# A change to a kernel

A Trainium2 kernel in raw Bass. Each change is traced through the code before it is run; then its result is given, and at the end why.

## The inputs

From the reference program:

~~~python
kernel_name = 'mk_decoder_postln_d2_seqx_r4_184c0b'
~~~

The reference program's inputs, by name, type and shape:

~~~text
x: float32 [1, 2048, 256]
ctx_768: float32 [1, 1601, 192]
L0_attn_conv_w: float32 [256, 1, 3, 3]
L0_attn_pe_w: float32 [256, 256]
L0_attn_qkv_w: float32 [768, 256]
L0_attn_out_w: float32 [256, 256]
L0_xattn_w_q: float32 [256, 1024]
L0_xattn_w_k: float32 [192, 1024]
L0_xattn_w_v: float32 [192, 1024]
L0_xattn_w_out: float32 [1024, 256]
L0_xattn_b_out: float32 [256]
L0_ffn_norm_weight: float32 [256]
L0_ffn_router_weight: float32 [16, 256]
L0_ffn_router_bias: float32 [16]
L0_ffn_fc1_weight: float32 [16, 1024, 256]
L0_ffn_fc1_bias: float32 [16, 1024]
L0_ffn_fc2_weight: float32 [16, 256, 1024]
L0_ffn_fc2_bias: float32 [16, 256]
L1_attn_wq: float32 [256, 2, 128]
L1_attn_wk: float32 [256, 2, 128]
L1_attn_wv: float32 [256, 2, 128]
L1_attn_wo: float32 [2, 128, 256]
L1_xattn_w_q: float32 [256, 256]
L1_xattn_b_q: float32 [256]
L1_xattn_w_k: float32 [192, 256]
L1_xattn_b_k: float32 [256]
L1_xattn_w_v: float32 [192, 256]
L1_xattn_b_v: float32 [256]
L1_xattn_w_o: float32 [256, 256]
L1_xattn_b_o: float32 [256]
L1_ffn_routing_token: float32 [256]
L1_ffn_gamma_light: float32 [256]
L1_ffn_w1_light: float32 [256, 128]
L1_ffn_b1_light: float32 [128]
L1_ffn_w2_light: float32 [128, 256]
L1_ffn_b2_light: float32 [256]
L1_ffn_gamma_heavy: float32 [256]
L1_ffn_w1_heavy: float32 [256, 1024]
L1_ffn_b1_heavy: float32 [1024]
L1_ffn_w2_heavy: float32 [1024, 256]
L1_ffn_b2_heavy: float32 [256]
~~~

## The kernel

This version passes the check below. Parts that the changes do not touch are left out, as marked.

~~~python
import concourse.bass as bass
import numpy as np
from concourse import mybir
from contextlib import ExitStack
F32 = mybir.dt.float32
BF16 = mybir.dt.bfloat16
F32R = mybir.dt.float32r
U32 = mybir.dt.uint32
ALU = mybir.AluOpType
ACT = mybir.ActivationFunctionType
AX = mybir.AxisListType
P = 128
T = 2048
D = 256
NT = T // P
DJ = D // P
# ... lines 17 to 19 left out
NC_ = (CTX + P - 1) // P
LAST = CTX - (NC_ - 1) * P
QG = 512
LN_EPS = 1e-5
BIG = 1e30
class Seq:
    def __init__(self, eng, sem):
        self.eng, self.sem, self.n = eng, sem, 0
    def __call__(self, ins):
        self.n += 1
        ins.then_inc(self.sem, 1)
        self.eng.wait_ge(self.sem, self.n)
FIRST = 64
def ge(eng, sem, value):
    eng.wait_ge(sem, value + FIRST)
# ... lines 35 to 40 left out
class Mem:
    def __init__(self, nc, ctx, sems):
        self.nc, self.ctx, self.sems = nc, ctx, sems
    def sb(self, name, shape, dt=F32):
        return self.ctx.enter_context(self.nc.sbuf_tensor(name, shape, dt))
    def ps(self, name, shape, dt=F32):
        return self.ctx.enter_context(self.nc.psum_tensor(name, shape, dt))
    def sem(self, name):
        self.sems.append(self.nc.alloc_semaphore(name=name))
        return self.sems[-1]
def l0_attention_heads(nc, A, G, sems):
    H, HD = 16, 16
    with ExitStack() as ctx:
        m = Mem(nc, ctx, sems)
        o_nat = G.o_nat
        qT = m.sb("qT", [P, 16, T], BF16)
        kT = m.sb("kT", [P, 8, T], BF16)
        v1 = m.sb("v1", [P, NT, 16, HD + 1], BF16)
        qp = m.sb("qp", [P, DJ, T], BF16)
# ... lines 60 to 69 stand in the diff
                    a, spot = c % 8 // 4, 4 * (c // 8) + c % 4
                    queue.dma_start(kT[64 * a:64 * a + HD, spot, cols], kp[mine, c // 8, cols]).then_inc(sem, 16)
        first, rest = slice(0, 512), slice(512, T)
        with ExitStack() as c1:
            m1 = Mem(nc, c1, sems)
            xp = m1.sb("xp", [P, DJ, T + 2])
# ... lines 76 to 102 stand in the diff
            with nc.Block() as block:
                @block.sync
                def _(sp):
                    x_in = A["xT"].rearrange("(j p) t -> p j t", p=P)
                    sp.dma_start(xp[:, :, 1:515], x_in[:, :, 0:514]).then_inc(s_in, 16)
                    sp.dma_start(cw[:, :, :], A["conv"].rearrange("(j p) k -> p j k", p=P)).then_inc(s_cw, 16)
# ... lines 109 to 119 stand in the diff
                    nc.gpsimd.memset(xp[:, :, T + 1:T + 2], 0.0).then_inc(s_edge, 1)
                    nc.gpsimd.memset(v1[:, :, :, HD:HD + 1], 1.0).then_inc(s_one, 1)
                    for c in range(16):
                        nc.gpsimd.memset(qT[:, c, :].bitcast(F32), 0.0).then_inc(s_zero, 1)
                    for c in range(8):
                        nc.gpsimd.memset(kT[:, c, :].bitcast(F32), 0.0).then_inc(s_zero, 1)
                    identities(nc, pool, G, s_set)
                @block.vector
# ... lines 128 to 139 stand in the diff
                                ins.then_inc(s_tap if i == 1 else s_conv, 1)
                    def embed(n):
                        dve.wait_ge(s_conv, 2 * n + 2)
                        for j in range(DJ):
                            dve.wait_ge(s_full, place["xs", n, j] + 1)
                            nc.vector.tensor_tensor(xs[:, j, n * 512:(n + 1) * 512], bank(("xs", n, j))[:, :],
                                                    xc[:, j, n * 512:(n + 1) * 512], ALU.add).then_inc(s_xs, 1)
                    def keys(n):
                        for j in range(DJ):
                            dve.wait_ge(s_full, place["k", n, j] + 1)
                            nc.vector.tensor_copy(kp[:, j, n * 512:(n + 1) * 512],
                                                  bank(("k", n, j))[:, :]).then_inc(s_k, 1)
                    dve.wait_ge(s_edge, 2)
                    dve.wait_ge(s_cw, 16)
                    dve.wait_ge(s_in, 16)
                    conv(0)
                    dve.wait_ge(s_in2, 16)
                    conv(1)
                    embed(0)
                    conv(2)
                    embed(1)
                    conv(3)
                    keys(0)
                    embed(2)
                    keys(1)
# ... lines 165 to 175 stand in the diff
                    for unit in order:
                        x, n, j = unit
                        wait_bank(pe_, unit)
                        if x == "xs":
                            pe_.wait_ge(s_conv, 2 * n + 2)
                        else:
                            pe_.wait_ge(s_xs, 2 * n + 2 if x != "v" else 8)
                        for k in range(DJ):
                            if x == "v":
                                mm = nc.tensor.matmul(bank(unit)[:, 0:D], xs[:, k, n * P:(n + 1) * P],
                                                      wqkv[:, k, 2 * D:3 * D], start=(k == 0), stop=(k == 1))
                                continue
                            w0 = j * P + (D if x == "k" else 0)
                            w = pe[:, k, w0:w0 + P] if x == "xs" else wqkv[:, k, w0:w0 + P]
                            src = xc if x == "xs" else xs
                            mm = nc.tensor.matmul(bank(unit)[:, :], w, src[:, k, n * 512:(n + 1) * 512],
                                                  start=(k == 0), stop=(k == 1))
# ... lines 193 to 208 stand in the diff
            NU = 4
            rows = [m2.sb(f"rows{i}", [P, T], BF16) for i in range(NU)]
            prT = [m2.sb(f"prT{i}", [P, 16, P], BF16) for i in range(NU)]
            mx = [m2.sb(f"mx{i}", [P, 2], BF16) for i in range(NU)]
            mb = [m2.sb(f"mb{i}", [P, 1]) for i in range(NU)]
            sb_ = [m2.sb(f"sums{i}", [P, 2], BF16) for i in range(2)]
# ... lines 215 to 221 stand in the diff
            def run(eng, step):
                for n in range(2 * NU):
                    step(n, n % NU)
                with eng.Fori(2, NS // NU - 1) as b:
                    for u in range(NU):
                        step(b * NU + u, u)
                for n in range(NS - NU, NS):
                    step(n, n % NU)
            with nc.Block() as block:
                @block.sync
                def _(sp):
                    sp.wait_ge(s_q, 8)
# ... lines 234 to 239 stand in the diff
                    def head(n):
                        return slice(n // 16 * P, n // 16 * P + P)
                    def scores(n, half):
                        if n == 64 and half == 0:
                            pe_.wait_ge(s_rest, 48 * 16)
                        if n >= 1:
                            pe_.wait_ge(s_rd, 2 * (n - 1) + half + 1)
                        for a in range(2):
                            rows_a = slice(64 * a, 64 * a + 64)
                            mm = nc.tensor.matmul(pS[half][:, a * 512:(a + 1) * 512], qT[rows_a, n % 16, head(n)],
                                                  kT[rows_a, 4 * half:4 * half + 4, head(n)], start=True, stop=True)
                        mm.then_inc(s_sc, 1)
                    def transposes(n, u, half):
                        pe_.wait_ge(s_df, 2 * n + half + 1)
                        if n >= 1:
                            pe_.wait_ge(s_ex, 2 * (n - 1) + half + 1)
                        for k in range(8):
                            kt = half * 8 + k
# ... lines 258 to 268 stand in the diff
                        if part == 1:
                            mm.then_inc(s_o, 1)
                    def step(n, u):
                        for half in range(2):
                            if n + 3 < NS:
                                scores(n + 3, half)
                            transposes(n, u, half)
# ... lines 276 to 282 stand in the diff
                    for n in range(NS):
                        step(n, n % NU)
                    for n in (NS - 2, NS - 1):
                        for part in range(2):
                            values(n, n % NU, part)
                @block.vector
                def _(dve):
                    def rounded(n, u, half):
                        wait(dve, s_tp, 2 * (n - NU) + 2, n - NU)
                        dve.wait_ge(s_sc, 2 * n + half + 1)
                        nc.vector.tensor_scalar(rows[u][:, half * 1024:(half + 1) * 1024], pS[half][:, :],
                                                1.0, None, ALU.mult, ALU.max,
# ... lines 295 to 298 left out
                    def sums(n, b):
                        dve.wait_ge(s_o, n + 2)
                        nc.vector.tensor_copy(sb_[b][:, :], pO[b][:, :, HD]).then_inc(s_sum, 2)
# ... lines 302 to 304 left out
                    def quotients(n, b):
                        dve.wait_ge(s_rc, n + 2)
                        nc.vector.tensor_tensor(o_nat[:, bass.ds(n % 16, 2), bass.ds((n // 16) * HD, HD)],
                                                pO[b][:, :, 0:HD],
                                                rs[b][:, :].unsqueeze(2).to_broadcast([P, 2, HD]), ALU.mult)\
                            .then_inc(s_oc, 2)
                    def step(n, u):
                        first = isinstance(n, int) and n == 0
                        outputs = u % 2 == 1 and (not isinstance(n, int) or n >= 7)
                        b = (u - 7) % NU // 2
                        if outputs:
                            sums(n - 7, b)
                        rounded(n, u, 0)
                        if not first:
                            maximum(n - 1, (u - 1) % NU)
                        if outputs:
                            recip(n - 7, b)
                        rounded(n, u, 1)
                        if outputs:
                            quotients(n - 7, b)
                    run(dve, step)
                    maximum(NS - 1, NU - 1)
                    for n in (NS - 6, NS - 4, NS - 2):
                        for part in (sums, recip, quotients):
                            part(n, n % NU // 2)
                @block.gpsimd
                def _(pool):
                    def step(n, u):
                        pool.wait_ge(s_mx, n + 1)
                        pool.sem_inc(s_go, 1)
                        for half in range(2):
                            r = rows[u][:, half * 1024:(half + 1) * 1024]
                            nc.gpsimd.tensor_scalar(r, r, -1.0, mb[u][:, 0:1], ALU.mult, ALU.add).then_inc(s_df, 1)
                    run(pool, step)
                @block.scalar
                def _(act):
                    def step(n, u):
                        wait(act, s_o, n - NU + 1, n - NU)
                        for half in range(2):
# ... lines 344 to 350 stand in the diff
def setup(nc, m, G, sems):
    G.ident = m.sb("ident", [P, P])
    G.ident_b = m.sb("ident_b", [P, P], BF16)
    G.ones = m.sb("ones", [P, P])
    G.ones_b = m.sb("ones_b", [P, P], BF16)
    G.scratch = m.sb("scratch", [P, 1])
def identities(nc, pool, G, s_set):
    nc.gpsimd.memset(G.ident[:, :], 0.0).then_inc(s_set, 1)
    nc.gpsimd.memset(G.ones[:, :], 1.0).then_inc(s_set, 1)
    nc.gpsimd.memset(G.ones_b[:, :], 1.0).then_inc(s_set, 1)
# ... lines 361 to 366 left out
def l0_attention_out(nc, A, G, sems):
    with ExitStack() as ctx:
# ... lines 369 to 374 left out
        pX = [m.ps(f"pX{i}", [P, 2 * P], BF16) for i in range(2)]
        pY = [m.ps(f"pY{i}", [P, 2, D]) for i in range(2)]
        pZ = [m.ps(f"pZ{i}", [P, 2, D]) for i in range(2)]
        pV = [m.ps(f"p0pV{i}", [P, 512]) for i in range(2)]
# ... lines 379 to 383 left out
        with nc.Block() as block:
# ... lines 385 to 390 left out
            def _(pe_):
                def values(t):
                    for a in range(2):
                        if t >= 1:
                            pe_.wait_ge(s_vc, 2 * t - 1 + a)
                        for j in range(2):
                            mm = nc.tensor.matmul(pV[a][:, :], G.ctxT[:, j, t * P:(t + 1) * P],
# ... lines 398 to 409 left out
                def transposes(c):
                    for b in range(2):
                        if c >= 1:
                            pe_.wait_ge(s_zc, 2 * c - 1 + b)
                        for i in range(2):
                            t = 4 * c + 2 * b + i
                            pe_.wait_ge(s_nm, t + 1)
                            for j in range(DJ):
                                mm = nc.tensor.transpose(pZ[b][:, j, i * P:(i + 1) * P],
                                                         G.xN[:, t, j * P:(j + 1) * P], G.ident[:, :])
# ... lines 420 to 446 left out
            def _(act):
                def values(t):
                    for a in range(2):
                        act.wait_ge(s_v, 2 * t + a + 1)
                        nc.scalar.activation(G.v_all[:, t, a * 512:(a + 1) * 512], pV[a][:, :], ACT.Copy)\
# ... lines 452 to 456 left out
                def transposed(c):
                    for b in range(2):
                        t = 4 * c + 2 * b
                        act.wait_ge(s_z, 2 * c + b + 1)
                        nc.scalar.activation(G.xT[:, :, t * P:(t + 2) * P], pZ[b][:, :, :], ACT.Copy).then_inc(s_zc, 1)
                for c in range(0, 16, 2):
                    act.wait_ge(s_t, c + 1)
                    nc.scalar.activation(oT_rc[:, :, c, :], pX[0][:, :].rearrange("p (j n) -> p j n", j=DJ), ACT.Copy)\
# ... lines 465 to 481 left out
            def _(dve):
                def statistics(c):
                    for b in range(2):
                        t = 4 * c + 2 * b
                        both = G.xN[:, t:t + 2, :]
# ... lines 487 to 489 left out
                        for i in range(2):
                            nc.vector.bn_stats(st[:, t + i, :], G.xN[:, t + i, :]).then_inc(s_st, 1)
                            dve.wait_ge(s_st, t + i + 1)
                            nc.vector.bn_aggr(mv[:, t + i, :], st[:, t + i, :]).then_inc(s_mv, 1)
                def normalised(c):
# ... lines 495 to 498 left out
                    for t in range(4 * c, 4 * c + 4):
                        nc.vector.tensor_scalar(G.xN[:, t, :], G.xN[:, t, :], mv[:, t, 0:1], rstd[:, t:t + 1],
                                                ALU.subtract, ALU.mult).then_inc(s_nm, 1)
# ... lines 502 to 515 left out
def l0_cross_heads(nc, A, G, sems):
    H, HD = 16, 64
# ... lines 518 to 520 left out
    STEPS = GROUPS * NK
# ... lines 522 to 531 left out
        before = done(g, kt - 1) if kt else done(g - 1, NK - 1)
# ... lines 533 to 549 left out
    first = [("k", 0, r) for r in range(4)] + [("q", 0), ("q", 1)]
    later = [("v", t, a) for t in range(6, NC_) for a in range(2)]
    for i in range(done(-1, 0)):
        first.append(("max", i))
        if i % 3 == 0 and i // 3 < len(later):
            first.append(later[i // 3])
        if i == MX + 3:
            first.append(("shift", 0))
# ... lines 558 to 562 left out
    with ExitStack() as ctx:
# ... lines 564 to 587 left out
        pO = m.ps("x0pO", [P, QG])
        s_w, s_wv = [m.sem(f"x0_weights{i}") for i in "01"], m.sem("x0_wv")
        s_full, s_free = [m.sem(f"x0_slotfull{i}") for i in "012"], [m.sem(f"x0_slotfree{i}") for i in "012"]
        s_set, s_st, s_ex, s_pv = m.sem("x0_set"), m.sem("x0_scores"), m.sem("x0_exp"), m.sem("x0_values")
        s_hi, s_nm, s_sh, s_pa = m.sem("x0_high"), m.sem("x0_negmax"), m.sem("x0_shift"), m.sem("x0_added")
        s_oc, s_rc, s_on = m.sem("x0_outcopied"), m.sem("x0_recip"), m.sem("x0_normed")
        s_wo, s_bo, s_res, s_stat = m.sem("x0_wo"), m.sem("x0_bo"), m.sem("x0_biasadded"), m.sem("x0_stats")
        def bank(name):
            return pM[number[name] % 3]
        def filled(ins, name):
            ins.then_inc(s_full[number[name] % 3], 1)
        def emptied(ins, name):
            ins.then_inc(s_free[number[name] % 3], 1)
        def wait_filled(eng, name):
            eng.wait_ge(s_full[number[name] % 3], number[name] // 3 + 1)
        def wait_emptied(eng, name):
            eng.wait_ge(s_free[number[name] % 3], number[name] // 3 + 1)
# ... lines 605 to 609 left out
        def wait_added(eng, n):
            eng.wait_ge(s_pa, (NK - 1) * (n // NK) + max(n % NK, 1))
        with nc.Block() as block:
# ... lines 613 to 642 left out
            def _(pool):
# ... lines 644 to 652 left out
                for t in range(NT):
                    nc.gpsimd.tensor_tensor(G.xN[:, t, :], G.xN[:, t, :], bo[:, :], ALU.add).then_inc(s_res, 1)
# ... lines 655 to 669 left out
            def _(pe_):
# ... lines 671 to 744 left out
                def values(n):
# ... lines 746 to 750 left out
                    if kt == 0 and g >= 1:
                        pe_.wait_ge(s_oc, g)
# ... lines 753 to 776 left out
            def _(dve):
# ... lines 778 to 811 left out
                def normalise(g):
                    dve.wait_ge(s_rc, 4 * (g + 1))
                    dve.wait_ge(s_oc, g + 1)
                    if g >= 2:
                        wait_filled(dve, ("out", g - 2, 1))
                    nc.vector.tensor_tensor(on[g % 2][:, :], oc[:, :], rc[:, :], ALU.mult).then_inc(s_on, 1)
# ... lines 818 to 836 left out
                def statistics(t):
                    wait_emptied(dve, ("out", GROUPS - 4 + t // 4, t % 4 // 2))
                    nc.vector.bn_stats(G.st[:, t, :], G.xN[:, t, :]).then_inc(s_stat, 1)
# ... lines 840 to 860 left out
            def _(act):
                def high(name):
# ... lines 863 to 872 left out
                    nc.scalar.activation(dst, bank(name)[:, 0:w], ACT.Copy).then_inc(s_hi, 1)
# ... lines 874 to 879 left out
                def copy_out(g):
# ... lines 881 to 883 left out
                    nc.scalar.activation(oc[:, :], pO[:, :], ACT.Copy).then_inc(s_oc, 1)
# ... lines 885 to 912 left out
def l1_cross_heads(nc, A, G, sems):
    H, HD, W = 16, 16, 32
    KV = CTX + 1
    ROWS = 64
    STEPS = NC_
# ... lines 918 to 926 left out
        before = done(u, kt - 1) if kt else done(u - 1, STEPS - 1)
# ... lines 928 to 952 left out
    first = [(x, 0, r) for x in ("q", "k") for r in range(4)] + [("v", t) for t in range(NC_)]
# ... lines 954 to 962 left out
    with ExitStack() as ctx:
# ... lines 964 to 969 left out
        v1 = m.sb("x1v", [P, NC_, H, W])
# ... lines 971 to 987 left out
        pO = m.ps("x1pO", [P, QG])
        s_in, s_wq, s_bias, s_wv, s_one, s_vset = m.sem("x1_in"), m.sem("x1_wq"), m.sem("x1_bias"), m.sem("x1_wv"), m.sem("x1_onesrow"), m.sem("x1_vset")
        s_full, s_free = [m.sem(f"x1_slotfull{i}") for i in "012"], [m.sem(f"x1_slotfree{i}") for i in "012"]
        s_st, s_ex, s_pv, s_oc = m.sem("x1_scores"), m.sem("x1_exp"), m.sem("x1_values"), m.sem("x1_outcopied")
# ... lines 992 to 995 left out
        def bank(name):
            return pM[number[name] % 3]
        def filled(ins, name):
            ins.then_inc(s_full[number[name] % 3], 1)
        def emptied(ins, name):
            ins.then_inc(s_free[number[name] % 3], 1)
        def wait_filled(eng, name):
            eng.wait_ge(s_full[number[name] % 3], number[name] // 3 + 1)
        def wait_emptied(eng, name):
            eng.wait_ge(s_free[number[name] % 3], number[name] // 3 + 1)
# ... lines 1006 to 1011 left out
        with nc.Block() as block:
            @block.sync
            def _(sp):
                sp.dma_start(wq[:, :, :], A["x1_wq"].rearrange("(j p) n -> p j n", p=P)).then_inc(s_wq, 16)
                sp.dma_start(bias[:, :], A["x1_bqk"]).then_inc(s_bias, 16)
                sp.dma_start(wk[:, :, :], A["x1_wk"].rearrange("(j p) n -> p j n", p=CJ)).then_inc(s_in, 16)
                sp.dma_start(ctxT[0:CJ, :, :], A["ctxP"].rearrange("(j p) t -> p j t", p=CJ)).then_inc(s_in, 16)
# ... lines 1019 to 1047 left out
            def _(pool):
# ... lines 1049 to 1060 left out
                nc.gpsimd.memset(v1[:, :, :, HD:W], 0.0).then_inc(s_vset, 1)
                pool.wait_ge(s_vset, 1)
                nc.gpsimd.memset(v1[:, :, :, HD:HD + 1], 1.0).then_inc(s_vset, 1)
# ... lines 1064 to 1067 left out
                for t in range(NT):
                    nc.gpsimd.tensor_tensor(G.xN[:, t, :], G.xN[:, t, :], bo[:, :], ALU.add).then_inc(s_res, 1)
            @block.tensor
            def _(pe_):
                def project(name):
# ... lines 1073 to 1075 left out
                    pe_.wait_ge(*((s_wq, 16) if x == "q" else (s_in, 32)))
# ... lines 1077 to 1104 left out
                def norm(name):
                    u = name[1]
                    pe_.wait_ge(s_oc, u + 1)
# ... lines 1108 to 1147 left out
                def values(n, part):
# ... lines 1149 to 1151 left out
                    if kt == 0:
                        if u == 0:
                            pe_.wait_ge(s_vset, 2 + NC_)
                        else:
                            pe_.wait_ge(s_oc, u)
# ... lines 1157 to 1185 left out
            def _(dve):
# ... lines 1187 to 1217 left out
                def norm(name):
# ... lines 1219 to 1221 left out
                    nc.vector.reciprocal(rc[u % 2][:, :, :], sums[:, :, :, HD]).then_inc(s_rc, 1)
# ... lines 1223 to 1251 left out
                def statistics(c):
                    for t in range(4 * c, 4 * c + 4):
                        wait_emptied(dve, ("out", 1, c, t % 4 // 2))
                        nc.vector.bn_stats(st[:, t, :], G.xN[:, t, :]).then_inc(s_bs, 1)
                        dve.wait_ge(s_bs, t + 1)
                        nc.vector.bn_aggr(mv[:, t, :], st[:, t, :]).then_inc(s_mv, 1)
                def normalised(c):
# ... lines 1259 to 1262 left out
                    for t in range(4 * c, 4 * c + 4):
                        nc.vector.tensor_scalar(G.xN[:, t, :], G.xN[:, t, :], mv[:, t, 0:1], rstd[:, t:t + 1],
                                                ALU.subtract, ALU.mult).then_inc(s_nd, 1)
# ... lines 1266 to 1285 left out
            def _(act):
# ... lines 1287 to 1303 left out
                def exponentials(u, kt, g):
                    step = u * STEPS + kt
# ... lines 1306 to 1308 left out
                    if step >= 3:
                        act.wait_ge(s_pv, step - 2)
                    nc.scalar.activation(pr[step % 3][0:r, g::2, :], pST[n % 2][0:r, :, :], ACT.Exp,
                                         scale=HD ** -0.5).then_inc(s_ex, 1)
                def copy_out(u):
# ... lines 1314 to 1316 left out
                    nc.scalar.activation(oc[u % 2][:, :], pO[:, :], ACT.Copy).then_inc(s_oc, 1)
# ... lines 1318 to 1356 left out
def l1_self_attention(nc, A, G, sems, acc_d):
    H, HD = 2, 128
# ... lines 1359 to 1389 left out
    first = project(0) + maxima(0) + project(1) + [("shift", 0)]
# ... lines 1391 to 1394 left out
    with ExitStack() as ctx:
# ... lines 1396 to 1424 left out
        pO = m.ps("a1pO", [P, QG])
        s_full, s_free = [m.sem(f"a1_full{i}") for i in range(3)], [m.sem(f"a1_free{i}") for i in range(3)]
        s_w, s_wv, s_wo = [m.sem(f"a1_w{h}") for h in range(H)], m.sem("a1_wv"), m.sem("a1_wo")
        s_rot, s_set, s_eps = [m.sem(f"a1_tables{c}") for c in range(NG)], m.sem("a1_masks"), m.sem("a1_epsset")
        s_zero, s_cos, s_sin, s_add, s_hi, s_lo = m.sem("a1_zeroed"), m.sem("a1_cos"), m.sem("a1_sin"), m.sem("a1_rotated"), m.sem("a1_high"), m.sem("a1_low")
        s_nm, s_st, s_ex, s_pv = (m.sem("a1" + k) for k in ("_negmax", "_scores", "_exp", "_values"))
        s_pa, s_oc, s_res = m.sem("a1_added"), m.sem("a1_outcopied"), m.sem("a1_residual")
        s_bs, s_mv, s_sd, s_rs, s_nd = (m.sem("a1" + k) for k in ("_stats", "_meanvar", "_dev", "_devinv", "_normed"))
        def bank(name):
            return pM[number[name] % 3]
        def filled(ins, name):
            ins.then_inc(s_full[number[name] % 3], 1)
        def emptied(ins, name):
            ins.then_inc(s_free[number[name] % 3], 1)
        def wait_filled(eng, name):
            eng.wait_ge(s_full[number[name] % 3], number[name] // 3 + 1)
        def wait_emptied(eng, name):
            eng.wait_ge(s_free[number[name] % 3], number[name] // 3 + 1)
# ... lines 1443 to 1449 left out
        with nc.Block() as block:
# ... lines 1451 to 1475 left out
            def _(pool):
                for i in range(2):
                    nc.gpsimd.memset(shift[i][:, :].bitcast(F32), 0.0).then_inc(s_zero, 1)
# ... lines 1479 to 1521 left out
            def _(pe_):
# ... lines 1523 to 1533 left out
                def value_rows(name):
                    pe_.wait_ge(s_wv, 16)
                    wait_emptied(pe_, ("z", name[1] // 2, 0))
                    wait_emptied(pe_, ("z", name[1] // 2, 1))
                    for i in range(2):
                        t = 2 * name[1] + i
                        for j in range(DJ):
                            mm = nc.tensor.matmul(bank(name)[:, i * D:(i + 1) * D], G.xT[:, j, t * P:(t + 1) * P],
                                                  wv[:, j, :], start=(j == 0), stop=(j == DJ - 1))
                    filled(mm, name)
# ... lines 1544 to 1573 left out
                def out(name):
                    _, x, b = name
                    pe_.wait_ge(s_wo, 16)
                    pe_.wait_ge(s_oc, x + 1)
# ... lines 1578 to 1620 left out
                def values(n):
# ... lines 1622 to 1624 left out
                    if u == 0 and x >= 1:
                        pe_.wait_ge(s_oc, x)
# ... lines 1627 to 1647 left out
            def _(dve):
                def rotated(name):
# ... lines 1650 to 1657 left out
                    nc.vector.tensor_tensor(mine[:, :], bank(name)[:, :], cos[:, here], ALU.mult).then_inc(s_cos, 1)
# ... lines 1659 to 1680 left out
                def shifts(name):
                    x = name[1]
                    wait_filled(dve, name)
                    dve.wait_ge(s_zero, 2)
# ... lines 1685 to 1705 left out
                def statistics(c):
                    for t in range(4 * c, 4 * c + 4):
                        wait_emptied(dve, ("out", H * c + 1, t % 4 // 2))
                        nc.vector.bn_stats(st[:, t, :], G.xN[:, t, :]).then_inc(s_bs, 1)
                        dve.wait_ge(s_bs, t + 1)
                        nc.vector.bn_aggr(mv[:, t, :], st[:, t, :]).then_inc(s_mv, 1)
                def normalised(c):
# ... lines 1713 to 1716 left out
                    for t in range(4 * c, 4 * c + 4):
                        nc.vector.tensor_scalar(G.xN[:, t, :], G.xN[:, t, :], mv[:, t, 0:1], rstd[:, t:t + 1],
                                                ALU.subtract, ALU.mult).then_inc(s_nd, 1)
                def expert_rows(c):
# ... lines 1721 to 1728 left out
                    for t in range(4 * c, 4 * c + 4):
                        nc.vector.scalar_tensor_tensor(G.xN[:, t, :], ex[:, t, 0:D], rd[:, t:t + 1], G.xN[:, t, :],
                                                       ALU.mult, ALU.add).then_inc(s_r3, 1)
                        dve.wait_ge(s_r3, t + 1)
                        nc.vector.bn_stats(st3[:, t, :], G.xN[:, t, :]).then_inc(s_b3, 1)
                        dve.wait_ge(s_b3, t + 1)
                        nc.vector.bn_aggr(mv3[:, t, :], st3[:, t, :]).then_inc(s_mv3, 1)
                def expert_normalised(c):
# ... lines 1737 to 1740 left out
                    for t in range(4 * c, 4 * c + 4):
                        nc.vector.tensor_scalar(G.xN[:, t, :], G.xN[:, t, :], mv3[:, t, 0:1], rstd3[:, t:t + 1],
                                                ALU.subtract, ALU.mult).then_inc(s_nd3, 1)
# ... lines 1744 to 1772 left out
            def _(act):
                def high(name):
# ... lines 1775 to 1780 left out
                    nc.scalar.activation(dst, ta["qk".index(kind)][:, :], ACT.Copy).then_inc(s_hi, 1)
                def value_rows(name):
                    t = 2 * name[1]
                    wait_filled(act, name)
                    emptied(nc.scalar.activation(v_all[:, t:t + 2, :], bank(name)[:, :]
                                                 .rearrange("p (t d) -> p t d", t=2), ACT.Copy), name)
# ... lines 1787 to 1807 left out
                def copy_out(x):
# ... lines 1809 to 1811 left out
                    nc.scalar.activation(oc[x % 2][:, :], pO[:, :], ACT.Copy).then_inc(s_oc, 1)
# ... lines 1813 to 1848 left out
def l0_moe(nc, A, G, sems, rows_d, acc_d):
    E, CAP, F = 16, P, 1024
    FT = F // P
    W = D + E
    AW = D + 1
    SLOTS, ROWS, BIASES = 6, 4, 4
    with ExitStack() as ctx:
# ... lines 1856 to 1873 left out
        with ExitStack() as c1:
            m1 = Mem(nc, c1, sems)
# ... lines 1876 to 1881 left out
            first, second = slice(0, E), slice(2 * E, 3 * E)
# ... lines 1883 to 1911 left out
            with nc.Block() as block:
                @block.sync
                def _(sp):
                    sp.dma_start(nw[:, :], A["moe_nw"].partition_broadcast(P)).then_inc(s_in, 16)
                    sp.dma_start(rw[:, :, :], A["moe_rwT"].rearrange("(j p) n -> p j n", p=P)).then_inc(s_in, 16)
                    sp.dma_start(rb[:, :], A["moe_rb"]).then_inc(s_in, 16)
# ... lines 1918 to 1981 left out
                def _(pe_):
                    pe_.wait_ge(s_in, 48)
# ... lines 1984 to 2011 left out
                def _(dve):
# ... lines 2013 to 2016 left out
                    def statistics(c):
                        for t in range(4 * c, 4 * c + 4):
                            nc.vector.bn_stats(G.st[:, t, :], G.xN[:, t, :]).then_inc(s_st, 1)
                            dve.wait_ge(s_st, t - 7)
                            nc.vector.bn_aggr(G.mv[:, t, :], G.st[:, t, :]).then_inc(s_mv, 1)
                    def normalised(c):
# ... lines 2023 to 2026 left out
                        for t in range(4 * c, 4 * c + 4):
                            nc.vector.tensor_scalar(G.xN[:, t, :], G.xN[:, t, :], G.mv[:, t, 0:1], rstd[:, t:t + 1],
                                                    ALU.subtract, ALU.mult).then_inc(s_nm, 1)
                    def scaled(c):
# ... lines 2031 to 2034 left out
                        for t in range(4 * c, 4 * c + 4):
                            nc.vector.scalar_tensor_tensor(xr[:, t, 0:D], G.xN[:, t, :], rr[:, t:t + 1], nw[:, :],
                                                           ALU.mult, ALU.mult).then_inc(s_xr, 1)
# ... lines 2038 to 2041 left out
                    dve.wait_ge(s_in, 48)
# ... lines 2043 to 2080 left out
        with ExitStack() as c2:
            m2 = Mem(nc, c2, sems)
# ... lines 2083 to 2201 left out
def l1_ffn(nc, A, G, sems, z_d, out_d):
# ... lines 2203 to 2214 left out
    order = [("transpose", t) for t in range(NT)]
# ... lines 2216 to 2236 left out
    with ExitStack() as ctx:
# ... lines 2238 to 2282 left out
        with nc.Block() as block:
            @block.sync
            def _(sp):
# ... lines 2286 to 2299 left out
                for q in range(4):
                    sp.wait_ge(s_nm, 4 * q + 4)
                    sp.dma_start(out_d.rearrange("(t p) d -> p t d", p=P)[:, 4 * q:4 * q + 4, :],
                                 G.xN[:, 4 * q:4 * q + 4, :]).then_inc(s_od, 16)
                sp.wait_ge(s_od, 64)
            @block.gpsimd
            def _(pool):
# ... lines 2307 to 2312 left out
                nc.gpsimd.partition_all_reduce(gm[:, :], sm[:, :], P, bass.bass_isa.ReduceOp.max).then_inc(s_gm, 1)
# ... lines 2314 to 2316 left out
                for t in range(NT):
                    pool.wait_ge(s_xn, t + 1)
                    nc.gpsimd.tensor_tensor(G.xN[:, t, :], G.xN[:, t, :], b2[:, 0:D], ALU.add).then_inc(s_pre, 1)
                for t in range(NT):
# ... lines 2321 to 2324 left out
                    nc.gpsimd.tensor_tensor(G.xN[:, t, :], G.xN[:, t, :], yb[:, t, 0:D], ALU.add).then_inc(s_yl, 1)
# ... lines 2326 to 2368 left out
            def _(act):
# ... lines 2370 to 2378 left out
                for j in range(DJ):
                    nc.scalar.activation(w1l[:, j, :], w1l[:, j, :], ACT.Copy, scale=gl[:, j:j + 1]).then_inc(s_sw, 1)
# ... lines 2381 to 2516 left out
    G = Shared()
# ... lines 2518 to 2524 left out
        G.o_nat = m.sb("o_nat", [P, NT, D], BF16)
        G.xN = m.sb("g_xN", [P, NT, D])
        G.s_x = m.sem("p0_x")
        l0_attention_heads(nc, A, G, sems)
        G.xT = m.sb("g_xT", [P, DJ, T])
        G.st, G.mv = m.sb("g_lnst", [P, NT, 6]), m.sb("g_lnmv", [P, NT, 2])
# ... lines 2531 to 2592 left out
~~~

## The check

Each version is built for the chip and then run in the instruction-level simulator with its race detector on. The run must end, and the outputs must be finite and agree with the reference within bounds. A version can fail by a data race, a semaphore race, a deadlock, NaN or inf, wrong values, a read of memory that it has not written, or a refusal by the build. The simulator fills memory that was never written with NaN and refuses most reads of bytes that still belong to an earlier tile. The race detector takes semaphore waits and drains, with what follows from them, as order. Queue order serves between TensorE's matmuls and transposes, except in the row-tile case below; on another engine it does not order a compute instruction's write after an earlier compute instruction's read, whatever the distance. It also counts as data races, when nothing orders them, two engines on one PSUM bank and 32-partition quadrant, reads included; two matmuls from different row tiles of one tiling mode into one bank and quadrant; and two Pool instructions in which different Q7 cores both read or both write the same 16 partitions, the cores being counted from each operand's start partition. A wait on an engine's compute instruction covers its earlier compute instructions. Most reads of SBUF or PSUM bytes last written under another tensor's name are refused, padding included.

## Change 1, to the kernel above

~~~diff
--- before.py
+++ after.py
@@ -60,10 +60,15 @@
         kp = m.sb("kp", [P, DJ, T], BF16)
         s_zero, s_one = m.sem("c_zeroed"), m.sem("c_one")
         s_first, s_rest = m.sem("c_rows_first"), m.sem("c_rows_rest")
-        def rows_of(queue, x, cs, cols, sem):
+        s_firstk, s_va = m.sem("c_rows_first_k"), m.sem("c_v")
+        wqkv = m.sb("wqkv", [P, DJ, 3 * D])
+        xs = G.xN[:, :, :].rearrange("p t d -> p (t d)").rearrange("p (j n) -> p j n", j=DJ)
+        def rows_of(queue, x, cs, cols, sem, zeroed=None):
             for c in cs:
                 mine = slice(16 * (c % 8), 16 * (c % 8) + 16)
                 if x == "q":
+                    if zeroed is not None:
+                        queue.wait_ge(zeroed, c + 1)
                     for a in range(2):
                         queue.dma_start(qT[64 * a:64 * a + HD, c, cols], qp[mine, c // 8, cols]).then_inc(sem, 16)
                 else:
@@ -76,27 +81,22 @@
             xc = m1.sb("xc", [P, DJ, T])
             cw = m1.sb("cw", [P, DJ, 3])
             pe = m1.sb("pe", [P, DJ, D])
-            wqkv = m1.sb("wqkv", [P, DJ, 3 * D])
             pA = [m1.ps(f"pA{i}", [P, 512]) for i in range(6)]
-            xs = xp[:, :, 0:T]
             s_in, s_in2, s_cw, s_w, s_edge, s_set = (m.sem(n) for n in ("c_in", "c_in_rest", "c_cw", "c_w", "c_edge", "set"))
             s_tap, s_conv, s_full = m.sem("c_tap"), m.sem("c_conv"), m.sem("c_unitfull")
-            s_xs, s_q, s_k, s_va, s_vd = (m.sem("c_" + k) for k in ("xs", "q", "k", "v_even", "v_odd"))
+            s_xs, s_q, s_k, s_tap0 = (m.sem("c_" + k) for k in ("xs", "q", "k", "tap_first"))
             order = [("xs", 0, 0), ("xs", 0, 1)]
             for n in range(4):
                 if n < 3:
                     order += [("xs", n + 1, 0), ("xs", n + 1, 1)]
                 order += [("q", n, 0), ("q", n, 1), ("k", n, 0), ("k", n, 1)]
-            order += [("v", t, 0) for t in range(NT)]
+            order += [("v", 0, 0)]
             place = {unit: i for i, unit in enumerate(order)}
             def bank(unit):
                 return pA[place[unit] % 6]
             def wait_emptied(eng, unit):
                 x, n, j = unit
-                if x == "v":
-                    eng.wait_ge(s_vd if n % 2 else s_va, n // 2 + 1)
-                else:
-                    eng.wait_ge({"xs": s_xs, "q": s_q, "k": s_k}[x], 2 * n + j + 1)
+                eng.wait_ge({"xs": s_xs, "q": s_q, "k": s_k}[x], 2 * n + j + 1)
             def wait_bank(eng, unit):
                 if place[unit] >= 6:
                     wait_emptied(eng, order[place[unit] - 6])
@@ -109,11 +109,8 @@
                     sp.dma_start(xp[:, :, 515:T + 1], x_in[:, :, 514:T]).then_inc(s_in2, 16)
                     sp.dma_start(pe[:, :, :], A["peT"].rearrange("(j p) n -> p j n", p=P)).then_inc(s_w, 16)
                     sp.dma_start(wqkv[:, :, :], A["qkvT"].rearrange("(j p) n -> p j n", p=P)).then_inc(s_w, 16)
-                    sp.wait_ge(s_zero, 24)
                     sp.wait_ge(s_q, 2)
-                    rows_of(sp, "q", range(16), first, s_first)
-                    sp.wait_ge(s_k, 2)
-                    rows_of(sp, "k", range(16), first, s_first)
+                    rows_of(sp, "q", range(16), first, s_first, s_zero)
                 @block.gpsimd
                 def _(pool):
                     nc.gpsimd.memset(xp[:, :, 0:1], 0.0).then_inc(s_edge, 1)
@@ -128,12 +125,12 @@
                 def _(dve):
                     def conv(n):
                         cols = slice(n * 512, (n + 1) * 512)
-                        for j in range(DJ):
-                            nc.vector.tensor_scalar(xc[:, j, cols], xp[:, j, n * 512:n * 512 + 512], cw[:, j, 0:1],
-                                                    None, ALU.mult).then_inc(s_tap, 1)
                         for i in (1, 2):
                             for j in range(DJ):
-                                dve.wait_ge(s_tap, 4 * n + 2 * (i - 1) + j + 1)
+                                if i == 1:
+                                    dve.wait_ge(s_tap0, 2 * n + j + 1)
+                                else:
+                                    dve.wait_ge(s_tap, 2 * n + j + 1)
                                 ins = nc.vector.scalar_tensor_tensor(
                                     xc[:, j, cols], xp[:, j, n * 512 + i:n * 512 + i + 512], cw[:, j, i:i + 1],
                                     xc[:, j, cols], ALU.mult, ALU.add)
@@ -165,11 +162,6 @@
                     embed(3)
                     keys(2)
                     keys(3)
-                    for t in range(1, NT, 2):
-                        dve.wait_ge(s_full, place["v", t, 0] + 1)
-                        nc.vector.tensor_copy(v1[:, t, :, 0:HD],
-                                              bank(("v", t, 0))[:, 0:D].rearrange("p (c d) -> p c d", d=HD))\
-                            .then_inc(s_vd, 1)
                 @block.tensor
                 def _(pe_):
                     pe_.wait_ge(s_w, 32)
@@ -193,16 +185,32 @@
                         mm.then_inc(s_full, 1)
                 @block.scalar
                 def _(act):
-                    for n in range(4):
+                    def first_tap(n):
+                        for j in range(DJ):
+                            nc.scalar.activation(xc[:, j, n * 512:(n + 1) * 512], xp[:, j, n * 512:n * 512 + 512],
+                                                 ACT.Copy, scale=cw[:, j, 0:1]).then_inc(s_tap0, 1)
+                    def queries(n):
                         for j in range(DJ):
                             act.wait_ge(s_full, place["q", n, j] + 1)
                             nc.scalar.activation(qp[:, j, n * 512:(n + 1) * 512], bank(("q", n, j))[:, :], ACT.Copy)\
                                 .then_inc(s_q, 1)
-                    for t in range(0, NT, 2):
-                        act.wait_ge(s_full, place["v", t, 0] + 1)
-                        nc.scalar.activation(v1[:, t, :, 0:HD],
-                                             bank(("v", t, 0))[:, 0:D].rearrange("p (c d) -> p c d", d=HD),
-                                             ACT.Copy).then_inc(s_va, 1)
+                    act.wait_ge(s_edge, 2)
+                    act.wait_ge(s_cw, 16)
+                    act.wait_ge(s_in, 16)
+                    first_tap(0)
+                    act.wait_ge(s_in2, 16)
+                    for n in range(1, 4):
+                        first_tap(n)
+                    queries(0)
+                    act.wait_ge(s_k, 2)
+                    act.wait_ge(s_zero, 24)
+                    rows_of(act, "k", range(16), first, s_firstk)
+                    for n in range(1, 4):
+                        queries(n)
+                    act.wait_ge(s_full, place["v", 0, 0] + 1)
+                    nc.scalar.activation(v1[:, 0, :, 0:HD],
+                                         bank(("v", 0, 0))[:, 0:D].rearrange("p (c d) -> p c d", d=HD),
+                                         ACT.Copy).then_inc(s_va, 1)
         with ExitStack() as c2:
             m2 = Mem(nc, c2, sems)
             NS = H * 16
@@ -215,7 +223,10 @@
             rs = [m2.sb(f"rs{i}", [P, 2]) for i in range(2)]
             pS = [m2.ps(f"pS{i}", [P, 1024]) for i in range(2)]
             pP = [m2.ps(f"pP{i}", [P, 8, P], BF16) for i in range(2)]
-            pO = [m2.ps(f"pO{i}", [P, 2, HD + 1]) for i in range(2)]
+            pOV = [m2.ps(f"pO{i}", [P, 512]) for i in range(2)]
+            pO = [b[:, 0:2 * (HD + 1)].rearrange("p (a d) -> p a d", a=2) for b in pOV]
+            pV = pOV[0][:, 256:256 + D]
+            s_vt = m.sem("a_vtile")
             s_sc, s_rd, s_mx = m.sem("a_scores"), m.sem("a_rounded"), m.sem("a_max")
             s_go, s_df, s_tp, s_ex = m.sem("a_begun"), m.sem("a_diff"), m.sem("a_transposed"), m.sem("a_exp")
             s_o, s_sum, s_rc, s_oc = m.sem("a_out"), m.sem("a_sum"), m.sem("a_recip"), m.sem("a_outcopied")
@@ -234,6 +245,7 @@
                     rows_of(sp, "q", range(16), rest, s_rest)
                     sp.wait_ge(s_k, 8)
                     rows_of(sp, "k", range(16), rest, s_rest)
+                    sp.wait_ge(s_vt, NT - 1)
                     sp.dma_start(G.xN[:, :, :], A["x"].rearrange("(t p) d -> p t d", p=P)).then_inc(G.s_x, 16)
                 @block.tensor
                 def _(pe_):
@@ -258,11 +270,20 @@
                             mm = nc.tensor.transpose(pP[half][:, k, :], rows[u][:, kt * P:(kt + 1) * P],
                                                      G.ident_b[:, :])
                         mm.then_inc(s_tp, 1)
+                    def value_tile(t):
+                        for k in range(DJ):
+                            mm = nc.tensor.matmul(pV, xs[:, k, t * P:(t + 1) * P], wqkv[:, k, 2 * D:3 * D],
+                                                  start=(k == 0), stop=(k == 1))
+                        mm.then_inc(s_vt, 1)
                     def values(n, u, part):
                         if part == 0:
                             pe_.wait_ge(s_ex, 2 * n + 2)
                             if u % 2 == 0 and n >= 4:
                                 pe_.wait_ge(s_oc, n - 2)
+                            if n % 16 == 12 and n // 16 + 1 < NT:
+                                pe_.wait_ge(s_va, n // 16 + 2)
+                            if n % 16 == 8 and n // 16 + 1 < NT:
+                                value_tile(n // 16 + 1)
                         for kt in range(8 * part, 8 * part + 8):
                             mm = nc.tensor.matmul(pO[u // 2][:, u % 2, :], prT[u][:, kt, :], v1[:, n // 16, kt, :],
                                                   start=(kt == 0), stop=(kt == 15))
@@ -276,7 +297,9 @@
                             if n >= 2:
                                 values(n - 2, (u - 2) % NU, half)
                     pe_.wait_ge(s_one, 1)
-                    pe_.wait_ge(s_first, 48 * 16)
+                    pe_.wait_ge(s_first, 32 * 16)
+                    pe_.wait_ge(s_firstk, 16 * 16)
+                    pe_.wait_ge(s_va, 1)
                     for n in range(3):
                         scores(n, 0)
                         scores(n, 1)
@@ -344,7 +367,21 @@
                             act.wait_ge(s_tp, 2 * n + half + 1)
                             nc.scalar.activation(prT[u][:, half * 8:(half + 1) * 8, :], pP[half][:, :, :], ACT.Exp,
                                                  scale=-1.0 / HD ** 0.5).then_inc(s_ex, 1)
-                    run(act, step)
+                    def value_rows(h):
+                        act.wait_ge(s_vt, h + 1)
+                        act.wait_ge(s_o, 16 * h + 10)
+                        nc.scalar.activation(v1[:, bass.ds(h + 1, 1), :, 0:HD],
+                                             pV.rearrange("p (o c d) -> p o c d", o=1, d=HD), ACT.Copy).then_inc(s_va, 1)
+                    def head(h):
+                        for k in range(16):
+                            step(h * 16 + k, k % NU)
+                            if k == 12:
+                                value_rows(h)
+                    head(0)
+                    with act.Fori(1, NT - 1) as h:
+                        head(h)
+                    for n in range(NS - 16, NS):
+                        step(n, n % NU)
 def wait(eng, sem, value, step):
     if not isinstance(step, int) or step >= 0:
         eng.wait_ge(sem, value)
~~~

### Trace

1. The hunks, in order.
   - Outer scope: `wqkv` and `xs` move out of `c1`, `xs` now as a view of `G.xN`; `s_firstk` is new and `s_va` moves here too, now named `c_v`; `rows_of` gains `zeroed`.
   - Conv scope: `xs` leaves `xp`; `order` keeps only `("v", 0, 0)`; `s_tap0` is new; `s_vd` goes.
   - Sync: q rows wait on `s_zero` per chunk; k rows leave.
   - Vector: the first tap moves away and the wait is on `s_tap0`; the odd v copies go.
   - Scalar: first taps, queries, k-row DMAs, v tile 0.
   - Second scope: `pOV`, each 512 fp32 wide, holds `pO` (columns 0 to 33), and `pV` is columns 256 to 511 of `pOV[0]`; `s_vt` is new.
   - Sync 2: the load into `G.xN` waits for `s_vt`.
   - Tensor: `value_tile` and waits on `s_va`.
   - Scalar 2: `value_rows`, and a loop per head.

2. Space and shape. `G.xN` has 16·256 = 4096 fp32 per partition, equal to 2·2048, so `xs` fits as a view under one name. `wqkv` is 6144 bytes. With qT 65536, kT 32768, v1 8704, qp and kp 16384, o_nat 8192, xN 16384, wqkv 6144 and the c1 tensors 34856, the sum is about 189 KB plus the small identities. That is well below 208 KiB. PSUM in the second scope: `pS` 4 banks, `pP` 2, `pOV` 2, in all 8. It fits.

3. Is the bank order for v right? `("v", 0, 0)` has place 24 and waits for place 18, `("k", 2, 0)`, so `s_k` ≥ 5. No later unit waits for v to be emptied. This closes.

4. Conv. The scalar engine waits `s_edge` 2, `s_cw` 16 and `s_in` 16 before `first_tap(0)`, which reads xp columns 0 to 511, and `s_in2` before the rest. The vector engine waits `s_tap0` 2n+j+1, then `s_tap` 2n+j+1 for the third tap. For n=3, j=1 that is 8 and 8, which match the counts. Could `queries(0)` block the taps? All four `first_tap` calls precede it, so no cycle. `embed` now writes `G.xN`, not `xp`, so the earlier overwrite hazard on xp is gone.

5. Row DMAs. Queue sp waits `s_zero` ≥ c+1 for chunk c. Pool memsets qT chunks in order, and each increments once, so count c+1 covers chunk c. The k rows wait `s_zero` 24 and `s_k` 2. The totals are 16·2 DMAs of q, 512 = 32·16, and 16 of k, 256 = 16·16; the tensor waits match.

6. Does the reload of `G.xN` race with `xs` reads? `sp.wait_ge(s_vt, NT - 1)` waits 15. `value_tile` runs for tiles 1 to 15, one increment each, at n = 8, 24, ..., 232. The last read precedes the load. Tile 0 was read in the earlier block, on the same tensor queue, ahead of these. This closes.

7. `value_tile` against accumulation groups in `pOV[0]`. At n=8, u=0, the tensor engine waits `s_oc` ≥ 6, so the vector reads of pairs up to (4,5) are over, and `values(7, ...)` in the other bank is finished. The two matmuls open and close a group. Then `values(8)` starts with `first_mm`, which by the Trainium skill's PSUM page clears bits over the bank but not data, so `pV` keeps its contents. No two open groups overlap here.

8. Scalar read of `pV` against tensor writes. `value_rows(h)` waits `s_vt` ≥ h+1 and `s_o` ≥ 16h+10, so `values(16h+8)` and `values(16h+9)` in bank 0 are over. The pairs 10, 11 go to bank 1. `values(16h+12)` waits `s_va` ≥ h+2, which is 1 from tile 0 plus h+1 copies, so it follows the copy. Tensor and scalar are ordered.

9. Does anything order that scalar read against the vector reads of the same bank? For h=0, pair (8,9) lies in `pO[0]`, and the vector engine evacuates it by `sums(n - 7, b)` and `quotients(n - 7, b)` at n=15, where u=3 and b = (3−7)%4//2 = 0. `sums(8)` waits only `s_o` ≥ 10, the same count as the scalar engine. Both then read `pOV[0]` on all 128 partitions.
   - Vector before scalar? `value_rows(0)` comes after scalar step 12, which needs `s_tp` ≥ 26, that is tensor step 12. That step's transposes need `s_df` 26, from `maximum(12)` in vector step 13, and its `scores(15, 1)` need `s_rd` 30, from `rounded(14, 1)`. All these precede `sums(8)`, which is at the head of vector step 15. So the scalar copy may run before or during `sums(8)` and `quotients(8)`.
   - Scalar before vector? The copy signals only `s_va`, which only the tensor engine waits on, at `values(12, 0)` in tensor step 14, after `transposes(14, 0)`. Those need `maximum(14)`, which the vector engine issues after `sums(8)` in step 15. `quotients(8)` comes after `rounded(15, 1)`, which needs `s_sc` 32 from tensor step 12, not step 14. So that direction is not established either.

10. Could the left-out lines give the order? Lines 295 to 298 and 302 to 304 belong to the vector engine. A wait there would have to name `s_va`, a semaphore this change newly ties to the copy, or an exponential issued after it; and `sums(8)` is shown whole, with its single wait. The order in the other direction would need a scalar wait on `s_oc`, `s_sum` or `s_rc`; `value_rows` is printed whole and waits on `s_vt` and `s_o` alone. The suspicion stands.

11. Is it an offence, given that both only read, in disjoint columns? The Trainium skill's PSUM page says any two of the three engines on one bank and 32-partition quadrant collide, reads against reads included, disjoint columns too. The check counts the same. The pattern repeats for each head, with pair 16h+8.

12. The other places. `act.Fori(1, NT - 1)` covers heads 1 to 14, and the tail runs n = 240 to 255. The copy of v tile h+1 at step 16h+12 is waited on before `values(16h+12)`, so no tensor read of the next tile precedes it. A cycle? The scalar engine needs `s_o` 16h+10 and `s_tp` of step 16h+12, both issued in tensor steps before 16h+14, where the wait on `s_va` stands. No cycle.

13. Weighing: space, counts, accumulation bits and progress close. What remains is the scalar read of `pV` in `pOV[0]` and the vector reads of `pO[0]`, with no semaphore chain either way, at the first head already. The forecast is a data race, reported as a PSUM bank conflict, before any value could be compared.

Verdict before the run: it fails with a data race (chance of passing: 7 in 100).

### Result

The version failed with a data race.

~~~text
PsumBankConflict: PSUM bank conflict (core 0): Activation READ(pO0) and the earlier DVE READ(pO0) both use PSUM bank 6, partitions 0-31, and nothing orders them: the earlier instruction is DVE instruction #89 and engine Activation is only synchronized with DVE instructions through #88.
Prior Instruction I-11781 : DVE TensorCopy out=[dt.bfloat16@sums0_set:[[2, 128], [1, 2]]] in=[dt.float32@pO0_set+16:[[512, 128], [17, 2]]]  update:S[a_sum]+=2
Current Instruction I-12030 : ACT Activation wait:S[a_out]>=10 out=[dt.bfloat16@v1_set+272:[[4352, 128], [17, 16], [1, 16]]] in=[dt.float32@pO0_set+256:[[512, 128], [1, 256]], 0, 1, 0] func=ActivationFunctionType.Copy  update:S[c_v]++1
~~~

## Trying a fix

Step 9 found this: the message's `Activation READ(pO0)`, waiting `S[a_out]>=10`, is `value_rows(0)`; DVE #89, the read at `pO0_set+16` into `sums0`, is `sums(8)`. A repair must put `quotients(8)` before the copy; `sums(12)` already follows it through `s_va` and `s_o`.

~~~diff
--- before.py
+++ after.py
@@ -371,4 +371,5 @@
                         act.wait_ge(s_vt, h + 1)
                         act.wait_ge(s_o, 16 * h + 10)
+                        act.wait_ge(s_oc, 16 * h + 10)
                         nc.scalar.activation(v1[:, bass.ds(h + 1, 1), :, 0:HD],
                                              pV.rearrange("p (o c d) -> p o c d", o=1, d=HD), ACT.Copy).then_inc(s_va, 1)
~~~

`s_oc` reaches 16h+10 at `quotients(16h+8)`, so both vector reads precede the copy, and the next, `sums(16h+12)`, follows `values(16h+12)` and its `s_va` wait. The new risk is a cycle: for h=0 vector step 15 needs tensor step 12, whose printed waits reach scalar step 11 only, before the copy. Left-out vector lines and a fault hidden behind the first message remain possible, but a pass is likely. Chance of passing: 88 in 100.

The patched version passed the check.

The run confirms that the `s_oc` wait removes the conflict, without a cycle, under the check; the patched version was not run on a chip. It cures the fault: the copy follows both vector reads of the pair. The copy, and the scalar work queued behind it, can no longer run before or during them. The "must" of the try is too strong: a vector wait on `s_va` for the copy, ahead of `sums(8)`, would also order the pair; that was not run. The kept `s_o` wait is now implied by the `s_oc` wait through `sums`. No other printed place needs the same repair.

## Why change 1 failed

The deciding rule is in the Trainium skill's PSUM page and in the check: two engines on one bank and quadrant conflict, reads included. Before the change the v copies read the `pA` banks in the conv block, and the scalar engine did not touch `pO`. A chip would be harmed when the reads overlap: the page gives `PSUM_COLLISION` and mostly wrong data. That was not run.

The trace in hindsight. Step 9 decided it: it named the bank, the equal `s_o` ≥ 10 and `sums(8)`, and the message shows that pair. Its bound through `rounded(14, 1)` agrees with "through #88".

One statement is too wide. Step 11 says "The pattern repeats for each head"; `value_rows` runs for heads 0 to 14, 15 copies, since the last 16 steps call `step` alone.

Step 10 rested on left-out vector lines; the message confirms that they gave no order for `sums(8)`. Its claim that the other direction "would need a scalar wait on `s_oc`, `s_sum` or `s_rc`" is too narrow: order after `sums(8)` can also come through `s_rd` and the tensor engine, since `scores(16, 1)` waits for `rounded(15, 1)`. The conflict with `quotients(8)` is not named by the failing run.

The patched version settles the space and accumulation doubts of steps 2 and 7 under the check, since it differs by one wait alone. The cycle doubt of step 12 goes with them: the patched copy waits for more, and the run still ends.

To carry over. When a change places a new tile in the spare columns of a PSUM bank, check that any two engines which access that bank on the same quadrant, reads included and whatever the columns, are ordered one after the other, in either direction. That both wait for the same matmul does not order them against each other.
